# A change to a kernel

A Trainium2 kernel in Tile for eight cores. Each change is traced through the code before it is run; then its result is given, and at the end why.

## The inputs

From the reference program:

~~~python
kernel_name = 'mk_cond_resid_d4_seqx_r4_5d671f'
~~~

The reference program's inputs, by name, type and shape, before any split over the cores:

~~~text
x: bfloat16 [128, 64, 1024]
cond_128: bfloat16 [128, 128]
fside_S_0: bfloat16 [64]
L0_cond_weight: bfloat16 [64, 16, 9]
L0_cond_c_weight: bfloat16 [64, 128]
L1_cond_W0: bfloat16 [128, 128]
L1_cond_b0: bfloat16 [128]
L1_cond_W1: bfloat16 [128, 128]
L1_cond_b1: bfloat16 [128]
L1_cond_W2: bfloat16 [128, 8]
L1_cond_b2: bfloat16 [8]
L1_cond_weight: bfloat16 [8, 64, 64, 1]
L1_cond_bias_k: bfloat16 [8, 64]
L2_cond_W0: bfloat16 [128, 128]
L2_cond_b0: bfloat16 [128]
L2_cond_W1: bfloat16 [128, 128]
L2_cond_b1: bfloat16 [128]
L2_cond_W2: bfloat16 [128, 8]
L2_cond_b2: bfloat16 [8]
L2_cond_weight: bfloat16 [8, 64, 64, 1]
L2_cond_bias_k: bfloat16 [8, 64]
L3_cond_W0: bfloat16 [128, 128]
L3_cond_b0: bfloat16 [128]
L3_cond_W1: bfloat16 [128, 128]
L3_cond_b1: bfloat16 [128]
L3_cond_W2: bfloat16 [128, 8]
L3_cond_b2: bfloat16 [8]
L3_cond_weight: bfloat16 [8, 64, 64, 1]
L3_cond_bias_k: bfloat16 [8, 64]
~~~

## The kernel

This version passes the check below.

~~~python
import concourse.bass as bass
from concourse import libnrt, mybir
from concourse.libnrt import PhysicalAddress
BF = mybir.dt.bfloat16
F32 = mybir.dt.float32
ACTF = mybir.ActivationFunctionType
ALU = mybir.AluOpType
AX = mybir.AxisListType
ENG = mybir.EngineType
L = 1024
NP = 8
NS = 16
R8 = ("core_a", "core_b", "hbm")
def input_shard_spec():
    return {"x": (R8, None, None), "cond_128": (R8, None)}
C_ID, C_ME, C_MH, C_END = 0, 128, 132, 148
def _bc(ap, dims):
    return bass.AP(ap.tensor, ap.offset, [list(ap.ap[0])] + [list(d) for d in dims])
def kernel(tc, ins, outs):
    nc = tc.nc
    with (
        tc.tile_pool(name="sb", bufs=1) as sb,
        tc.tile_pool(name="ps", bufs=1, space=bass.MemoryType.PSUM) as ps,
        tc.manual_schedule(engines={ENG.PE, ENG.Activation, ENG.DVE, ENG.SP, ENG.Pool}),
    ):
        _body(tc, nc, ins, outs[0], sb, ps)
def _body(tc, nc, ins, out, sb, ps):
    x = ins["x"]
    W = lambda l, n: ins["L%d_cond_%s" % (l + 1, n)]
    cores = list(range(8))
    S, A, G, V = nc.sync, nc.scalar, nc.gpsimd, nc.vector
    mm = nc.tensor.matmul
    cst = sb.tile([128, C_END], BF, name="cst")
    cond = sb.tile([32, 128], BF, name="cond")
    w0 = sb.tile([32, 3, 4, 128], BF, name="w0")
    w1 = sb.tile([128, 3, 128], BF, name="w1")
    w2 = sb.tile([128, 3, 8], BF, name="w2")
    brow = sb.tile([3, 264], BF, name="brow")
    fcol = sb.tile([64, 1], BF, name="fcol")
    cw = sb.tile([64, 16, 9], BF, name="cw")
    ccw = sb.tile([64, 128], BF, name="ccw")
    wn = sb.tile([64, 8, 64], BF, name="wn")
    w23 = sb.tile([128, 2, 256], BF, name="w23")
    bkx = sb.tile([128, 3, 64], BF, name="bkx")
    xs = [sb.tile([128, L + 8], BF, name="xs%d" % p) for p in range(NP)]
    xd = lambda p: x[2 * p : 2 * p + 2].rearrange("s c l -> (s c) l")
    h1p = sb.tile([128, 3, 48], BF, name="h1p")
    ee = sb.tile([128, 8, 16], BF, name="ee")
    dg = sb.tile([128, 48], BF, name="dg")
    dummy = sb.tile([1, 1], F32, name="dummy")
    zero = sb.tile([128, 128], BF, name="zero")
    V.memset(dummy[:], 0.0)
    V.memset(cond[:], 0.0)
    V.memset(zero[:], 0.0)
    V.memset(bkx[:], 0.0)
    V.memset(h1p[:], 0.0)
    V.memset(ee[:], 0.0)
    V.memset(dg[:], 0.0)
    for p in range(NP):
        if p < NP - 1:
            V.memset(xs[p][:, 0:4], 0.0)
        V.memset(xs[p][:, L + 4 : L + 8], 0.0)
    A.activation(dummy[:], dummy[:], ACTF.Gelu)
    def lb(eng, l, which):
        c0, c1 = {"b0": (0, 128), "b1": (128, 256), "b2": (256, 264)}[which]
        eng.dma_start(out=brow[l : l + 1, c0:c1], in_=W(l, which)[:].unsqueeze(0))
    def lw(eng, l, which):
        if which == "W0":
            eng.dma_start(out=w0[:, l], in_=W(l, which)[:, :].rearrange("(b d) h -> d b h", b=4))
        else:
            eng.dma_start(out={"W1": w1, "W2": w2}[which][:, l, :], in_=W(l, which)[:, :])
    def lbk(eng, l):
        t = bkx[:, l]
        dst = bass.AP(t.tensor, t.offset, [[t.ap[0][0] * 16, 8], [1, 64]])
        eng.dma_start(out=dst, in_=W(l, "bias_k")[:, :])
    def lx(eng, p):
        eng.dma_start(out=xs[p][:, 4 : L + 4], in_=xd(p))
    lw(S, 0, "W0")
    S.dma_start(out=cond[0:16, :], in_=ins["cond_128"][:, :])
    lw(S, 1, "W0")
    lw(S, 2, "W0")
    lb(G, 0, "b0")
    lb(G, 1, "b0")
    G.affine_select(
        out=cst[:, C_ID : C_ID + 128],
        in_=zero[:],
        pattern=[[-1, 128]],
        compare_op=ALU.not_equal,
        fill=1.0,
        base=0,
        channel_multiplier=1,
    )
    lb(S, 2, "b0")
    for l in range(3):
        lw(S, l, "W1")
    lb(G, 0, "b1")
    lb(G, 1, "b1")
    lb(S, 2, "b1")
    G.dma_start(out=cw[:], in_=ins["L0_cond_weight"][:, :, :])
    lx(G, 0)
    for l in range(3):
        lw(S, l, "W2")
    lb(G, 1, "b2")
    lb(S, 2, "b2")
    lb(G, 0, "b2")
    S.dma_start(out=wn[:], in_=W(0, "weight")[:, :, :, 0].rearrange("k o i -> o k i"))
    for l in (1, 2):
        S.dma_start(out=w23[:, l - 1], in_=W(l, "weight")[:, :, :, 0].rearrange("k (h l) i -> (k h) (l i)", h=16))
    G.dma_start(out=ccw[:], in_=ins["L0_cond_c_weight"][:, :])
    lbk(G, 0)
    lbk(G, 1)
    lbk(G, 2)
    fs = ins["fside_S_0"][:]
    G.dma_start(out=fcol[:], in_=bass.AP(fs.tensor, fs.offset, [[1, 64], [1, 1]]))
    lx(S, 1)
    for p in range(2, NP - 1):
        lx(S, p)
    ident = cst[:, C_ID : C_ID + 128]
    selw = sb.tile([3, 3, 16], BF, name="selw")
    sel = selw[:].rearrange("p l n -> p (l n)")
    def bank(tag):
        return ps.tile([128, 512], F32, tag=tag, name=tag, bufs={"f": 4, "cv": 3, "m": 1}[tag])
    pd = bank("cv")
    def warm(n, cols=512):
        for _ in range(n):
            mm(pd[:, 0:cols], lhsT=zero[:], rhs=_bc(zero[:], [[0, cols // 128], [1, 128]]), start=True, stop=True)
    cT = sb.tile([32, 4, 32], BF, name="cT")
    h0 = sb.tile([128, 48], BF, name="h0")
    warm(6)
    V.transpose(cT[:].rearrange("e b n -> e (b n)"), cond[:])
    V.tensor_copy(selw[:], _bc(ident[0:3, 0:1], [[1, 3], [0, 16]]))
    with nc.allow_low_precision("sums of one 1 and zeros"):
        V.tensor_reduce(cst[0:64, C_ME : C_ME + 4], ident[0:64, 0:64].rearrange("p (g c) -> p g c", g=4), axis=AX.X, op=ALU.add)
        V.tensor_reduce(cst[:, C_MH : C_MH + 16], ident.rearrange("p (a f) -> p f a", f=16), axis=AX.X, op=ALU.add)
    ex = sb.tile([64, 9, 64], BF, name="ex")
    wc = sb.tile([128, 9, 64], BF, name="wc")
    cwv = cw[:]
    for k0, k1 in ((0, 5), (5, 9)):
        V.tensor_tensor(
            ex[:, k0:k1].rearrange("p k (g c) -> p k g c", g=4),
            bass.AP(cwv.tensor, cwv.offset + k0, [list(cwv.ap[0]), [1, k1 - k0], [0, 4], [9, 16]]),
            _bc(cst[0:64, C_ME : C_ME + 4], [[0, k1 - k0], [1, 4], [0, 16]]),
            op=ALU.mult,
        )
    cp = lambda eng: A.copy if eng is A else V.tensor_copy
    tb = {}
    def taps(k0, k1, eng):
        pt = bank("cv")
        id64 = cst[0:64, C_ID : C_ID + 64]
        for k in range(k0, k1):
            for s in range(2):
                d = pt[64 * s : 64 * s + 64, 64 * (k - k0) : 64 * (k - k0) + 64]
                mm(d, lhsT=ex[:, k], rhs=id64, start=True, stop=k != 4, skip_group_check=True)
                if k == 4:
                    mm(d, lhsT=id64, rhs=id64, start=False, stop=True, skip_group_check=True)
        tb[k0] = pt
        if eng:
            tapev(k0, k1, eng)
    def tapev(k0, k1, eng):
        n = k1 - k0
        cp(eng)(wc[:, k0:k1], tb[k0][:, 0 : 64 * n].rearrange("p (k o) -> p k o", k=n))
    def mlp(ops, bias, fill):
        ph = bank("f")
        for i, l in enumerate(range(3)):
            for b, (st, mv) in enumerate(ops(l)):
                mm(ph[:, 16 * l : 16 * l + 16], lhsT=st, rhs=mv, start=i == 0 and b == 0, stop=False, skip_group_check=True)
            fill(i)
        mm(ph[:, 0:48], lhsT=bias, rhs=sel, start=False, stop=True, skip_group_check=True)
        return ph
    ph = mlp(lambda l: [(w0[:, l, b, :], cT[:, b, 0:NS]) for b in range(4)], brow[:, 0:128], lambda i: warm(i == 1, 512))
    A.activation(h0[:], ph[:, 0:48], ACTF.Gelu)
    ys = [sb.tile([128, 512], BF, name="ys%d" % n) for n in range(NS)]
    res = [sb.tile([128, L], BF, name="res%d" % p) for p in range(NP)]
    cvb = {}
    def conv(p, k0, k1):
        if k0 == 0:
            cvb[p] = [bank("cv"), bank("cv")]
        for k in range(k0, k1):
            for s, j in ((0, 0), (1, 1), (0, 1), (1, 0)):
                h = slice(64 * s, 64 * s + 64)
                mm(
                    cvb[p][s][64 * j : 64 * j + 64, :],
                    lhsT=wc[h, k, :],
                    rhs=xs[p][h, 512 * j + k : 512 * j + k + 512],
                    start=k == 0,
                    stop=k == 8,
                )
    def conv0(i, k0, k1):
        if 0 not in cvb:
            cvb[0] = [bank("cv"), bank("cv")]
        for k in range(k0, k1):
            for s, j in ((0, 0), (1, 1), (0, 1), (1, 0)):
                h = slice(64 * s, 64 * s + 64)
                a = 512 * i + 256 * j + k
                mm(
                    cvb[0][s][64 * j : 64 * j + 64, 256 * i : 256 * i + 256],
                    lhsT=wc[h, k, :],
                    rhs=xs[0][h, a : a + 256],
                    start=k == 0,
                    stop=k == 8,
                    skip_group_check=True,
                )
    def cevac0(i):
        for s, eng in ((0, V), (1, A)):
            cp(eng)(ys[s][:, 256 * i : 256 * i + 256], cvb[0][s][:, 256 * i : 256 * i + 256])
    def cevac(p, s, eng):
        cp(eng)(ys[2 * p + s][:], cvb[p][s][:])
    warm(1)
    ph1 = mlp(lambda l: [(w1[:, l, :], h0[:, 16 * l : 16 * l + 16])], brow[:, 128:256], lambda i: warm(i == 1, 128))
    A.activation(_bc(h1p[:], [[64, 3], [1, 16]]), ph1[:, 0:48].rearrange("p (l n) -> p l n", l=3), ACTF.Gelu)
    warm(3)
    taps(0, 5, V)
    taps(5, 9, None)
    pl = bank("f")
    for l in (0, 1, 2):
        mm(pl[0:48, 0:8], lhsT=h1p[:, l, :], rhs=w2[:, l, :], start=l == 0, stop=False)
    mm(pl[0:48, 0:8], lhsT=sel, rhs=brow[:, 256:264], start=False, stop=True)
    nmax = sb.tile([48, 1], F32, name="nmax")
    V.tensor_reduce(nmax[:], pl[0:48, 0:8], axis=AX.X, op=ALU.max, negate=True)
    tapev(5, 9, V)
    conv0(0, 0, 3)
    ssum = sb.tile([48, 1], F32, name="ssum")
    rsum = sb.tile([48, 1], F32, name="rsum")
    A.activation(ee[0:48], _bc(pl[0:48, 0:8], [[1, 8], [0, 16]]), ACTF.Exp, bias=nmax[:], accum_out=ssum[:])
    wt = sb.tile([128, 4, 64], BF, name="wt")
    wnv = wn[:]
    pt = bank("f")
    for lo in range(4):
        mm(
            pt[:, 64 * lo : 64 * lo + 64],
            lhsT=bass.AP(wnv.tensor, wnv.offset + lo, [list(wnv.ap[0]), [4, 128]]),
            rhs=cst[0:64, C_ID : C_ID + 64],
            start=True,
            stop=True,
        )
    A.copy(wt[:].rearrange("p a o -> p (a o)"), pt[:, 0:256])
    pm = bank("m")
    ccT = sb.tile([32, 4, 64], BF, name="ccT")
    for b in range(4):
        mm(pm[0:32, 256 + 64 * b : 320 + 64 * b], lhsT=ccw[:, 32 * b : 32 * b + 32], rhs=cst[0:64, C_ID : C_ID + 64], start=True, stop=True)
    conv0(0, 3, 4)
    V.reciprocal(rsum[:], ssum[:])
    V.tensor_scalar(dg[0:48, :], cst[0:48, C_ID : C_ID + 48], rsum[:], 16.0, op0=ALU.mult, op1=ALU.mult)
    pa = bank("f")
    mm(pa[:, 0:48], lhsT=ee[:].rearrange("p k h -> p (k h)"), rhs=dg[:], start=True, stop=True)
    conv0(0, 4, 6)
    pas = sb.tile([128, 48], BF, name="pas")
    b1 = sb.tile([64, NS, 64], BF, name="b1")
    b2t = sb.tile([64, NS, 64], BF, name="b2t")
    b3t = sb.tile([64, NS, 64], BF, name="b3t")
    pr = sb.tile([64, NS, 64], BF, name="pr")
    mb = sb.tile([128, NS, 64], BF, name="mb")
    bm = sb.tile([64, 2, NS], BF, name="bm")
    ob = sb.tile([128, NP], F32, name="ob")
    cb = sb.tile([64, NS], BF, name="cb")
    class Chain:
        def __init__(self, n0, c, split=False):
            self.split = split
            self.n0, self.c, self.w = n0, c, 64 * c
            self.att = sb.tile([128, 3, 16, c], BF, name="att%d" % n0)
        def attg(self, src, l0=0, l1=3):
            n0, c, nl = self.n0, self.c, l1 - l0
            V.tensor_tensor(
                self.att[:, l0:l1],
                _bc(cst[:, C_MH : C_MH + 16], [[0, nl], [1, 16], [0, c]]),
                _bc(src[:, 16 * l0 + n0 : 16 * l0 + n0 + 1], [[16, nl], [0, 16], [1, c]]),
                op=ALU.mult,
            )
        def place(self, l):
            return getattr(self, "MAB"[l])
        def agg(self, *ls, seed=True):
            for l in ls:
                t = bank("f")
                setattr(self, "MAB"[l], t)
                if seed:
                    mm(
                        t[0:64, 0 : self.w],
                        lhsT=ident[:, 0:64],
                        rhs=_bc(cst[:, C_ID : C_ID + 1], [[1, 4], [4, 16], [0, self.c]]),
                        start=True,
                        stop=False,
                        skip_group_check=True,
                    )
            g = 16 * self.c
            for l in ls:
                for lo in range(4):
                    mm(
                        self.place(l)[0:64, g * lo : g * lo + g],
                        lhsT=w23[:, l - 1, 64 * lo : 64 * lo + 64] if l else wt[:, lo, :],
                        rhs=self.att[:, l].rearrange("p h n -> p (h n)"),
                        start=not seed,
                        stop=not seed or lo == 3,
                        skip_group_check=True,
                    )
        def aevac(self, l, eng, add=False):
            dst = {0: b1, 1: b2t, 2: b3t}[l][:, self.n0 : self.n0 + self.c, :].rearrange("p n (h l) -> p n h l", h=16)
            src = _bc(self.place(l)[0:64, 0:1], [[1, self.c], [self.c, 16], [16 * self.c, 4]])
            if not add:
                cp(eng)(dst, src)
            else:
                V.tensor_tensor(dst, src, _bc(cst[0:64, C_ID : C_ID + 1], [[0, self.c], [4, 16], [1, 4]]), op=ALU.add)
        def spot(self, i):
            if self.split:
                return (self.A, self.M)[i], self.w
            return None, self.w + 64 * i
        def qmm(self):
            for i in range(self.c):
                n = self.n0 + i
                t, o = self.spot(i)
                d = (t or self.A)[0:64, o : o + 64]
                if self.split:
                    mm(d, lhsT=b2t[:, n, :], rhs=cst[0:64, C_ID : C_ID + 64], start=True, stop=False, skip_group_check=True)
                mm(d, lhsT=b2t[:, n, :], rhs=b1[:, n, :], start=not self.split, stop=True, skip_group_check=True)
        def mmm(self):
            for i in range(self.c):
                n = self.n0 + i
                t, o = self.spot(i)
                o += 64 * self.split
                for d in range(2):
                    mm((t or self.M)[64 * d : 64 * d + 64, o : o + 64], lhsT=pr[:, n, :], rhs=b3t[:, n, :], start=True, stop=True, skip_group_check=True)
        def _pevac(self, dst, bank, h, o, eng):
            if self.split:
                for i, e in ((0, V), (1, A)):
                    cp(e)(dst[:, self.n0 + i, :], self.spot(i)[0][0:h, self.w + o : self.w + o + 64])
            else:
                cp(eng)(
                    dst[:, self.n0 : self.n0 + self.c, :],
                    bank[0:h, self.w : 2 * self.w].rearrange("p (n o) -> p n o", n=self.c),
                )
        def qevac(self, eng):
            self._pevac(pr, self.A, 64, 0, eng)
        def mevac(self, eng):
            self._pevac(mb, self.M, 128, 64, eng)
        def bias2(self):
            a, b = self.n0, self.n0 + self.c
            mm(pm[0:64, 112 + a : 112 + b], lhsT=bkx[:, 1, :], rhs=pas[:, 16 + a : 16 + b], start=True, stop=False, skip_group_check=True)
            for n in range(a, b):
                mm(pm[0:64, 112 + n : 113 + n], lhsT=b2t[:, n, :], rhs=bm[:, 0, n : n + 1], start=False, stop=True, skip_group_check=True)
            c = self.c // 2
            o = 128 + self.n0
            for s in range(2):
                v = pas[:, 32 + self.n0 + s : 32 + self.n0 + s + 1]
                mm(pm[64 * s : 64 * s + 64, o : o + c], lhsT=bkx[:, 2, :], rhs=_bc(v, [[2, c]]), start=True, stop=False, skip_group_check=True)
        def b2evac(self, eng):
            cp(eng)(bm[:, 1, self.n0 : self.n0 + self.c], pm[0:64, 112 + self.n0 : 112 + self.n0 + self.c])
        def bias3(self):
            self._cols(b3t, bm[:, 1], False)
        def bias1(self):
            self._cols(mb, cb, True)
        def _cols(self, st, v, stop):
            o = 128 + self.n0
            for i in range(self.c):
                n, s = self.n0 + i, i % 2
                d = pm[64 * s : 64 * s + 64, o + i // 2 : o + i // 2 + 1]
                mm(d, lhsT=st[0:64, n, :], rhs=v[:, n : n + 1], start=False, stop=stop, skip_group_check=True)
        def bevac(self, eng):
            c = self.c // 2
            cp(eng)(ob[:, self.n0 // 2 : self.n0 // 2 + c], pm[:, 128 + self.n0 : 128 + self.n0 + c])
    fb = {}
    def final(p):
        fb[p] = [bank("f"), bank("f")]
        for j in range(2):
            for s in range(2):
                h = slice(64 * j, 64 * j + 64)
                n = 2 * p + s
                mm(fb[p][j][64 * s : 64 * s + 64, :], lhsT=mb[h, n, :], rhs=ys[n][h, :], start=True, stop=True)
    def fevac(p, j, eng, a=0, b=512):
        dst, src = res[p][:, 512 * j + a : 512 * j + b], fb[p][j][:, a:b]
        if eng is A:
            A.activation(dst, src, ACTF.Identity, bias=ob[:, p : p + 1])
        else:
            V.tensor_scalar(dst, src, ob[:, p : p + 1], None, op0=ALU.add)
    def fevac4(p):
        for a in (0, 256):
            fevac(p, 0, V, a, a + 256)
            fevac(p, 1, A, a, a + 256)
    c0, c1, c2 = Chain(0, 2, split=True), Chain(2, 2), Chain(4, 4)
    c0.attg(pa, 0, 2)
    c0.attg(pa, 2, 3)
    V.tensor_copy(pas[:], pa[:, 0:48])
    A.copy(ccT[:].rearrange("e b o -> e (b o)"), pm[0:32, 256:512])
    c0.agg(1, 0, 2, seed=False)
    c0.aevac(1, V, add=True)
    c0.aevac(0, A)
    mm(pm[0:64, 96:112], lhsT=bkx[:, 0, :], rhs=pas[:, 0:16], start=True, stop=True)
    c0.aevac(2, V, add=True)
    V.tensor_copy(bm[:, 0], pm[0:64, 96:112])
    conv0(0, 6, 8)
    c0.qmm()
    c0.qevac(V)
    for b in range(4):
        mm(pm[0:64, 64:80], lhsT=ccT[:, b, :], rhs=cT[:, b, 0:NS], start=b == 0, stop=b == 3)
    c0.bias2()
    V.tensor_tensor(cb[:], pm[0:64, 64:80], _bc(fcol[:], [[0, 16]]), op=ALU.add)
    c0.b2evac(V)
    conv0(0, 8, 9)
    c0.mmm()
    c0.mevac(V)
    cevac0(0)
    conv0(1, 0, 2)
    c0.bias3()
    c0.bias1()
    c0.bevac(V)
    fb[0] = [[bank("f"), bank("f")], [bank("f"), bank("f")]]
    def final0(i):
        for j in range(2):
            for s, b in ((0, 0), (1, 0), (0, 1), (1, 1)):
                h = slice(64 * j, 64 * j + 64)
                a = 256 * i + 128 * b
                mm(
                    fb[0][j][b][64 * s : 64 * s + 64, 128 * i : 128 * i + 128],
                    lhsT=mb[h, s, :],
                    rhs=ys[s][h, a : a + 128],
                    start=True,
                    stop=True,
                    skip_group_check=True,
                )
    def fevac0(i, j):
        for b, eng in ((0, V), (1, A)):
            a = 512 * i + 256 * j + 128 * b
            dst, src = res[0][:, a : a + 128], fb[0][j][b][:, 128 * i : 128 * i + 128]
            if eng is A:
                A.activation(dst, src, ACTF.Identity, bias=ob[:, 0:1])
            else:
                V.tensor_scalar(dst, src, ob[:, 0:1], None, op0=ALU.add)
    final0(0)
    fevac0(0, 0)
    V.memset(xs[NP - 1][:, 0:8], 0.0)
    lx(S, NP - 1)
    fevac0(0, 1)
    conv0(1, 2, 9)
    cevac0(1)
    final0(1)
    fevac0(1, 0)
    fevac0(1, 1)
    c1.attg(pas)
    conv(1, 0, 4)
    c1.agg(1, 0)
    c1.aevac(1, V)
    c1.aevac(0, A)
    conv(1, 4, 5)
    c1.qmm()
    c1.agg(2)
    c1.qevac(V)
    c2.attg(pas)
    c1.aevac(2, A)
    conv(1, 5, 8)
    c1.mmm()
    c1.mevac(V)
    conv(1, 8, 9)
    cevac(1, 0, A)
    cevac(1, 1, V)
    c1.bias2()
    c1.b2evac(A)
    c2.agg(1, 0)
    c2.aevac(1, V)
    c2.aevac(0, A)
    c1.bias3()
    c1.bias1()
    c1.bevac(V)
    final(1)
    fevac4(1)
    conv(2, 0, 3)
    c2.qmm()
    c2.bias2()
    c2.agg(2)
    c2.qevac(V)
    c2.b2evac(V)
    c2.aevac(2, A)
    conv(2, 3, 6)
    c2.mmm()
    c2.mevac(V)
    c2.bias3()
    conv(2, 6, 9)
    c2.bias1()
    cevac(2, 0, A)
    cevac(2, 1, V)
    c2.bevac(V)
    chains = {4: (8, 4), 6: (12, 4)}
    for p in range(3, NP):
        c = Chain(*chains[p]) if p in chains else None
        if c:
            c.attg(pas)
        if p == 3:
            final(2)
            fevac4(2)
            conv(p, 0, 3)
        else:
            conv(p, 0, 3)
            final(p - 1)
            fevac(p - 1, 0, V)
            fevac(p - 1, 1, A)
        if c:
            c.agg(1, 0)
            c.aevac(1, V)
            c.aevac(0, A)
        conv(p, 3, 5)
        if c:
            c.qmm()
            c.bias2()
            c.agg(2)
            c.qevac(V)
            c.b2evac(V)
            c.aevac(2, A)
        conv(p, 5, 7)
        if c:
            c.mmm()
            c.mevac(V)
            c.bias3()
        conv(p, 7, 9)
        if c:
            c.bias1()
            c.bevac(V)
        cevac(p, 0, A)
        cevac(p, 1, V)
    final(NP - 1)
    fevac(NP - 1, 0, V)
    fevac(NP - 1, 1, A)
    land = [sb.tile([128, 7, L], BF, name="land%d" % p) for p in range(NP)]
    ov = out.rearrange("(r p s) c l -> p (s c) r l", r=8, p=NP)
    near, far, rest = (1, 4), (4, 8), (1, 8)
    qs = [(a, a + 256) for a in (0, 512, 256, 768)]
    hs = [(0, 512), (512, L)]
    pieces = [(0, [(a, a + 256)], side) for a in (0, 256, 512, 768) for side in (near, far)]
    pieces += [(1, [q], rest) for q in qs]
    pieces += [(2, [qs[0]], rest), (2, [qs[1]], rest), (2, qs[2:], rest)]
    pieces += [(p, [h], rest) for p in (3, 4) for h in hs] + [(p, [(0, L)], rest) for p in (5, 6, 7)]
    with tc.collective(replica_groups=[cores], shared_outs=[t[:] for t in land], sems=len(pieces)) as cc:
        for arm in tc.SwitchCoreId([ENG.Pool, ENG.SP], n=128):
            rank = arm.logical % 8
            base = arm.logical - rank
            phys = [libnrt.logical_to_physical_core_id(base + r, arm.node_id_4, trn_type="TRN2") for r in range(8)]
            masks = [libnrt.get_dma_mask_from_physical(phys[r], phys[0]) for r in range(8)]
            root = PhysicalAddress.from_phys(phys[0], node_id=arm.node_id_4)
            if rank:
                for i, (p, cols, (r0, r1)) in enumerate(pieces):
                    for a, b in cols if r0 <= rank < r1 else []:
                        cc.remote_dma(
                            land[p][:, rank - 1, a:b],
                            res[p][:, a:b],
                            remote_sem=cc.sems[i],
                            pid=root.pnc,
                            routing_id=root.rid,
                            dma_engine_mask=masks[rank],
                        )
            else:
                cc.wait_entry_barrier(synchronizes=[t[:] for t in land])
                def own(p):
                    nc.sync.dma_start(out=ov[p, :, 0], in_=res[p][:])
                def remote(i):
                    p, cols, (r0, r1) = pieces[i]
                    n = sum(bin(masks[r]).count("1") for r in range(r0, r1)) * len(cols)
                    v = [land[p][:, r0 - 1 : r1 - 1, a:b] for a, b in cols]
                    cc.wait_inc(cc.sems[i], n, acquire=v)
                    for (a, b), t in zip(cols, v):
                        nc.sync.dma_start(out=ov[p, :, r0:r1, a:b], in_=t)
                for i in range(len(pieces)):
                    if i == 0 or pieces[i][0] != pieces[i - 1][0]:
                        own(pieces[i][0])
                    remote(i)
~~~

## The check

Each version is built for the chip and then run in the instruction-level simulator with its race detector on. The run must end, and the outputs must be finite and agree with the reference within bounds. A version can fail by a data race, a semaphore race, a deadlock, NaN or inf, wrong values, a read of memory that it has not written, or a refusal by the build. The simulator fills memory that was never written with NaN and refuses most reads of bytes that still belong to an earlier tile. Tile gives a tile its slot at its first write; tiles of one tag take their slots in the order in which the code first writes them, while other ready work may be reordered; a deadlock over slots is found when the kernel is built.

## Change 1, to the kernel above

~~~diff
--- before.py
+++ after.py
@@ -186,14 +186,17 @@
                     stop=k == 8,
                 )
     def conv0(i, k0, k1):
-        if 0 not in cvb:
-            cvb[0] = [bank("cv"), bank("cv")]
+        if k0 == 0 and i == 0:
+            cvb[0] = [[bank("cv")[:, 0:256], bank("cv")[:, 0:256]]]
+        elif k0 == 0:
+            t = bank("cv")
+            cvb[0].append([t[:, 0:256], t[:, 256:512]])
         for k in range(k0, k1):
             for s, j in ((0, 0), (1, 1), (0, 1), (1, 0)):
                 h = slice(64 * s, 64 * s + 64)
                 a = 512 * i + 256 * j + k
                 mm(
-                    cvb[0][s][64 * j : 64 * j + 64, 256 * i : 256 * i + 256],
+                    cvb[0][i][s][64 * j : 64 * j + 64, :],
                     lhsT=wc[h, k, :],
                     rhs=xs[0][h, a : a + 256],
                     start=k == 0,
@@ -202,7 +205,7 @@
                 )
     def cevac0(i):
         for s, eng in ((0, V), (1, A)):
-            cp(eng)(ys[s][:, 256 * i : 256 * i + 256], cvb[0][s][:, 256 * i : 256 * i + 256])
+            cp(eng)(ys[s][:, 256 * i : 256 * i + 256], cvb[0][i][s])
     def cevac(p, s, eng):
         cp(eng)(ys[2 * p + s][:], cvb[p][s][:])
     warm(1)
@@ -234,15 +237,15 @@
             stop=True,
         )
     A.copy(wt[:].rearrange("p a o -> p (a o)"), pt[:, 0:256])
-    pm = bank("m")
-    ccT = sb.tile([32, 4, 64], BF, name="ccT")
-    for b in range(4):
-        mm(pm[0:32, 256 + 64 * b : 320 + 64 * b], lhsT=ccw[:, 32 * b : 32 * b + 32], rhs=cst[0:64, C_ID : C_ID + 64], start=True, stop=True)
     conv0(0, 3, 4)
     V.reciprocal(rsum[:], ssum[:])
     V.tensor_scalar(dg[0:48, :], cst[0:48, C_ID : C_ID + 48], rsum[:], 16.0, op0=ALU.mult, op1=ALU.mult)
     pa = bank("f")
     mm(pa[:, 0:48], lhsT=ee[:].rearrange("p k h -> p (k h)"), rhs=dg[:], start=True, stop=True)
+    pm = bank("m")
+    ccT = sb.tile([32, 4, 64], BF, name="ccT")
+    for b in range(4):
+        mm(pm[0:32, 256 + 64 * b : 320 + 64 * b], lhsT=ccw[:, 32 * b : 32 * b + 32], rhs=cst[0:64, C_ID : C_ID + 64], start=True, stop=True)
     conv0(0, 4, 6)
     pas = sb.tile([128, 48], BF, name="pas")
     b1 = sb.tile([64, NS, 64], BF, name="b1")
@@ -385,18 +388,17 @@
     mm(pm[0:64, 96:112], lhsT=bkx[:, 0, :], rhs=pas[:, 0:16], start=True, stop=True)
     c0.aevac(2, V, add=True)
     V.tensor_copy(bm[:, 0], pm[0:64, 96:112])
-    conv0(0, 6, 8)
+    conv0(0, 6, 9)
     c0.qmm()
     c0.qevac(V)
+    cevac0(0)
     for b in range(4):
         mm(pm[0:64, 64:80], lhsT=ccT[:, b, :], rhs=cT[:, b, 0:NS], start=b == 0, stop=b == 3)
+    c0.mmm()
+    c0.mevac(V)
     c0.bias2()
     V.tensor_tensor(cb[:], pm[0:64, 64:80], _bc(fcol[:], [[0, 16]]), op=ALU.add)
     c0.b2evac(V)
-    conv0(0, 8, 9)
-    c0.mmm()
-    c0.mevac(V)
-    cevac0(0)
     conv0(1, 0, 2)
     c0.bias3()
     c0.bias1()
~~~

### Trace

1. Hunks in order.
 - `conv0` allocation: i=0 makes `cvb[0] = [[tileA[:,0:256], tileB[:,0:256]]]` from tag "cv" (3 slots). i=1 takes one further "cv" tile `t` and appends `[t[:, 0:256], t[:, 256:512]]`.
 - `conv0` output: the destination becomes `cvb[0][i][s][64*j:64*j+64, :]`, 64 partitions by 256 fp32.
 - `cevac0`: the source becomes `cvb[0][i][s]`, 256 columns wide.
 - `pm`/`ccT`: the allocation and four transposing matmuls move behind the `pa` matmul. Tag "m" has 1 slot.
 - Chain 0: `conv0(0, 6, 9)` becomes one call. `cevac0(0)` moves up behind `c0.qevac(V)`. `c0.mmm()`/`c0.mevac(V)` move ahead of `c0.bias2()`.

2. Shapes and calls. The `conv0` calls are (0,0,3), (0,3,4), (0,4,6), (0,6,9), (1,0,2) and (1,2,9). Only (0,0,3) and (1,0,2) have `k0 == 0`, so each allocation branch runs once, and `cvb[0][1]` exists before (1,2,9). The rhs `xs[0][h, a : a + 256]` is 256 columns and the output is 256 columns. The highest read is a = 512 + 256 + 8 = 776, ending at 1032 = L + 8, inside the tile. All nine taps of i=0 are issued before `cevac0(0)`. Indices close.

3. Slots of "cv". Does the extra tile deadlock? The order of first writes is `pd`, taps(0,5), taps(5,9), tileA, tileB, `t`, then two for `conv(1, ...)`. With three slots, tileA follows the last `warm`, tileB follows `tapev(0, 5, V)`, and `t` follows `tapev(5,9,V)`. The `conv(1)` pair needs tileA and tileB, whose last readers are the copies of `cevac0(0)`; these are issued before `conv0(1, 0, 2)`. `conv(2, ...)` needs the slot of `t`, read by `cevac0(1)`, and then one from `cevac(1, ...)`. Every releasing reader stands earlier in the code than the waiting writer. No cycle.

4. The `pm` move. First writer: `mm(pm[0:32, 256 + 64 * b ...`, now behind `pa`. First reader: `A.copy(ccT..., pm[0:32, 256:512])`, later still. `ccT` is consumed by `lhsT=ccT[:, b, :]` after that copy. No use of `pm` lies between the old and the new place; closed.

5. The chain reorder. `mmm` reads `pr` (written by `qevac`) and `b3t` (written by `aevac(2, ...)`). Both are issued before it. It writes columns w+64 = 192..255 of banks A and M, and `qevac` reads columns 128..191 of those banks. Tile orders the PE write behind the VectorE and ScalarE reads of the same bank. `bias2` uses `b2t`, `bm[:, 0]` and `pas`, none of which `mmm` changes. `bias3` still follows `b2evac`, and `bias1` still follows both `mevac` and the `cb` add. Closed.

6. Two readers of `t`. `cevac0(1)` gives VectorE `t[:, 0:256]` and ScalarE `t[:, 256:512]`: one bank, the same partitions, two engines. The Trainium skill's PSUM page says that even two reads collide there. Tile serializes same-bank pairs of different engines within one tensor, so these two are ordered, at a cost in time only.

7. Two PE writers of `t`. Which rows of the array do they use? `h = slice(64 * s, 64 * s + 64)` selects `wc[h, k, :]` and `xs[0][h, ...]`: s=0 is the row tile at row 0, s=1 the one at row 64. The output is at partitions 64*j, the column tile. For i=0, s also selects the bank, so each row tile has its own bank. For i=1 both values of s write `t`.
 Trip k=0:
 (s0,j0): row 0, partitions 0-63, columns 0-255.
 (s1,j1): row 64, partitions 64-127, columns 256-511.
 (s0,j1): row 0, partitions 64-127, columns 0-255.
 (s1,j0): row 64, partitions 0-63, columns 256-511.
 The second and third are in different row tiles and write the same bank and quadrants 2-3. The third and fourth use different quadrants, but the fourth meets (s0,j0) of k=1 on quadrants 0-1 in the next trip. The pattern repeats for k=0..8.

8. Does anything order those pairs? All 36 matmuls are on the PE queue. The Trainium skill's PSUM page says that different row tiles cannot access the same bank at the same time, that software must synchronize them, and that such writes in one bank × quadrant raise a collision error. Tile gives two TensorE instructions queue order only, which does not suffice across row tiles. No semaphore stands between (s1,j1) and (s0,j1). Nothing closes it: a PSUM bank conflict.

9. Do other places in the code share a bank across row tiles? `final` sends rows 64*j to `fb[p][j]`, and `final0` to `fb[0][j][b]`: separate banks per row half. `conv` uses `cvb[p][s]`. `taps` puts two column tiles into one bank, but both come from rows 0-63. The `pm` operands all start at row 0. So the only new sharing is `t`.

10. The written-bits of `t`. `start=k == 0` clears the bits of the whole 2 KiB bank on the quadrants written. At k=0, (s0,j1) starts after (s1,j1) and clears the bits on quadrants 2-3, columns 256-511 included. (s1,j0) does the same to (s0,j0) on quadrants 0-1. At k=1, (s0,j0) and (s1,j1) have start False and meet clear bits, so they overwrite: their tap 0 is lost. (s0,j1) and (s1,j0) keep all nine taps. `skip_group_check=True` stands on these matmuls, so a check on groups need not stop this. In the i=0 half each quadrant of each bank has one start, so it is right.
 The result: `ys[0]` partitions 0-63 and `ys[1]` partitions 64-127, columns 256-511, lack tap 0, and wrong finite values reach the output through `final0(1)`.

11. Weighing. Slots, shapes, the `pm` move and the chain reorder close. Two faults remain, both in `t` and both on every schedule. The row-tile conflict arises at k=0 of `conv0(1, 0, 2)`, while the matmuls run with the race detector on. The lost tap 0 would show only when outputs are compared. If the detector does not watch two matmuls of one queue, wrong values would be the verdict instead. The forecast is a PSUM bank conflict between row tiles, met first.

Verdict before the run: it fails with a data race (chance of passing: 4 in 100).

### Result

The version failed with a data race.

~~~text
concourse.bass_interp.WorkerRaceCondition: Worker process crashed during simulation: 1 (exit code 1), 2 (exit code 1), 3 (exit code 1), 4 (exit code 1), 5 (exit code 1), 6 (exit code 1), 7 (exit code 1), 8 (exit code 1)
Worker 1 raised bass_rust.PsumBankConflict: PSUM bank conflict (core 0): PE WRITE(cv_407) and the earlier PE WRITE(cv_407) both use PSUM bank 1, partitions 64-95, and nothing orders them: the earlier instruction is PE instruction #260 and engine PE is only synchronized with PE instructions through #230. PSUM collision: two Tensor Engine matmuls from different row tiles (stationary operands at SBUF partitions 64 and 0, tiling mode 64x64) write the same PSUM bank quadrant (partitions 64-127 and 64-127) without ordering. The PE array runs different row tiles of one tiling mode concurrently; on tr [cut]
Prior Instruction I-409 :  PE Matmult out=[dt.float32@cv_407_set+33024:[[512, 64], [1, 256]]] in=[dt.bfloat16@xs0_114_set+66816:[[1032, 64], [1, 256]], dt.bfloat16@wc_203_set+36864:[[576, 64], [1, 64]]] start_tensor_calc=True stop_tensor_calc=False tile_size=(64, 64) tile_position=(64, 64) ldweights=False  layer=timed_kernel
Current Instruction I-410 :  PE Matmult out=[dt.float32@cv_407_set+32768:[[512, 64], [1, 256]]] in=[dt.bfloat16@xs0_114_set+768:[[1032, 64], [1, 256]], dt.bfloat16@wc_203_set:[[576, 64], [1, 64]]] start_tensor_calc=True stop_tensor_calc=False tile_size=(64, 64) tile_position=(0, 64) ldweights=False  layer=timed_kernel
Prior Instruction Traceback:
File "kernel.py", line 26, in kernel
_body(tc, nc, ins, outs[0], sb, ps)
File "kernel.py", line 402, in _body
conv0(1, 0, 2)
File "kernel.py", line 198, in conv0
mm(
~~~

## Trying a fix

Step 7's fault: cv_407 is t; I-409 is (s1,j1) at offset 33024 = 64*512 + 256, and I-410 is (s0,j1) at 32768, in partitions 64-127. PE is synchronized only through #230, not #260. Each s needs its own bank, which also cures step 10.

~~~diff
--- before.py
+++ after.py
@@ -190,6 +190,5 @@
             cvb[0] = [[bank("cv")[:, 0:256], bank("cv")[:, 0:256]]]
         elif k0 == 0:
-            t = bank("cv")
-            cvb[0].append([t[:, 0:256], t[:, 256:512]])
+            cvb[0].append([bank("cv")[:, 0:256], bank("cv")[:, 0:256]])
         for k in range(k0, k1):
             for s, j in ((0, 0), (1, 1), (0, 1), (1, 0)):
~~~

Each bank of i=1 now has one row tile, and its two starts clear different quadrants, so tap 0 survives. The new risk is the fourth convolution tile over three slots: it waits for the copy of the first tile by `cevac0(0)`, issued before `conv0(1, 0, 2)`. The pair of `conv(1, ...)` then waits for `cevac0(0)` and `cevac0(1)`, also issued earlier. No cycle appears, and the reordered chain touches no new bytes. Chance of passing: 92 in 100.

The patched version passed the check.

The patched version passed, which confirms that a bank per s in the second half removes the conflict and leaves the outputs within bounds; it was not run on a chip. The patch cures the fault and keeps the reorder and the separate first half. It gives up the shared tile: the second tile of i=1 waits for a copy of `cevac0(0)`. No other printed place needs mending.

## Why change 1 failed

The deciding rule is in the message and in the Trainium skill's PSUM page: different row tiles of one tiling mode may not write one bank quadrant unordered. Before the change `cvb[0][s]` gave each s, and so each row tile, its own bank. A chip would be harmed too: the skill measured error 1004 for such writes at four or more fp32 columns, and these are 256 wide (this kernel on a chip: not run).

The trace in hindsight. The forecast was right. Steps 7 and 8 decided it and hold: they name the pair and find queue order insufficient across row tiles. The result settles step 11's doubt whether the detector watches two matmuls of one queue: it does.

The second fault, step 10's lost tap 0, was not reached by the failing run, and no run tested it alone. It follows from the skill's rule that a first matmul clears the written-bits of the whole bank on its quadrants. The patched version lacks it, since in that half each bank has one start per pair of quadrants.

To carry over. When a change puts two accumulators into one PSUM bank, check whether their stationary operands start in different row tiles and whether their outputs share a quadrant; disjoint columns protect neither against the collision nor against a start clearing the other's written-bits.
